# A change to a kernel

A Trainium2 kernel in Tile for eight cores. Each change is traced through the code before it is run; then its result is given, and at the end why.

## The inputs

From the reference program:

~~~python
kernel_name = 'mk_decoder_postln_d1_seqx_r8_07e46f'
~~~

The reference program's inputs, by name, type and shape, before any split over the cores:

~~~text
x: bfloat16 [4, 256, 256]
ctx_1024: bfloat16 [4, 256, 128]
L0_attn_w_qkv: bfloat16 [6144, 256]
L0_attn_w_o: bfloat16 [256, 2048]
L0_xattn_Wq: bfloat16 [128, 128]
L0_xattn_bq: bfloat16 [128]
L0_xattn_Wk: bfloat16 [128, 128]
L0_xattn_bk: bfloat16 [128]
L0_ffn_weight: bfloat16 [256, 256]
L0_ffn_gate_w: bfloat16 [8, 256]
L0_ffn_A_w: bfloat16 [8, 16, 256]
L0_ffn_B_w: bfloat16 [8, 256, 16]
~~~

## The kernel

This version passes the check below.

~~~python
import functools
import numpy as np
import ml_dtypes
import concourse.bass as bass
from concourse import mybir
from concourse.masks import make_identity
from concourse.libnrt import (
    PhysicalAddress,
    get_dma_mask_from_physical,
    logical_to_physical_core_id,
    TRN2_NUM_CORES_PER_NODE,
)
from concourse.kernels.custom_comms.operand import DstId, remote_transfer
BF = mybir.dt.bfloat16
F = mybir.dt.float32
AF = mybir.ActivationFunctionType
ALU = mybir.AluOpType
AX = mybir.AxisListType
NODE = TRN2_NUM_CORES_PER_NODE
EPS = 1e-5
NEG = -1e30
HEADS = 4
CHIP = [list(range(8))]
@functools.cache
def phys_of(node_id):
    return [logical_to_physical_core_id(lg, node_id, trn_type="TRN2") for lg in range(NODE)]
def pick(mask, n, taken=0):
    free = [e for e in range(16) if (mask & ~taken) >> e & 1][:n]
    assert len(free) == n, (hex(mask), hex(taken), n)
    return sum(1 << e for e in free)
def input_shard_spec():
    return {
        "x": ("core_a", None, None),
        "ctx_1024": (("core_a", "core_b"), None, None),
        "L0_attn_w_o": (None, ("core_b", "hbm")),
    }
def rope_tables():
    inv = (1.0 / 10000.0 ** (np.arange(0, 128, 2, dtype=np.float32) / 128)).astype(np.float32)
    ang = np.arange(256, dtype=np.float32)[None, :] * np.concatenate([inv, inv])[:, None]
    return np.concatenate([np.cos(ang), np.sin(ang)], axis=1).astype(ml_dtypes.bfloat16)
def mask_tables():
    i = np.arange(128)[:, None]
    c = np.arange(128)[None, :]
    ok0 = (c <= i) & (c > i - 64)
    ok1 = ok0 | ((i < 64) & (c > 64 + i))
    z = np.float32(0.0)
    return np.concatenate([np.where(o, z, np.float32(NEG)) for o in (ok0, ok1)], axis=1).astype(ml_dtypes.bfloat16)
ORDER_A = """
XT0 XT1 eXT0:D eXT1:D Tq0 Tk0 eTq0:D eTk0:A Tq1 Pq01 eTq1:A Pq00 eq01:D Tk1 eq00:A Pk00 eTk1:D Pk01 mq00:D
ek00:A Pq11 mq01:D ek01:A CT rq01:D Pq10 rq00:P eCT:A mk00:D Tv eq11:A mk01:D CP eq10:A eTv:D Pk11 rk01:P
eCP:A Pk10 rk00:D ek11:A mq11:D CE mq10:P ek10:A M0 cmax M1 S0 mk10:D cexp mk11:D V1 N0 V0 rk10:P eV1:A V3
rq10:D E0a N1 M2 rq11:P V2 eV0:A rk11:D cnorm E0b M3 FI S1 E1a eV3:D n0:P eV2:A TW N2 E1b MIX FF N3 E2a CM
n1:P eTW:D TP0 E2b eFF:D E3a TP1 n2:P eTP0:D eTP1:D O0 E3b n3a:D O1 LO eO0:A TP2 n3b:D TP3a eO1:A Y0 eTP2:D
eCM:A eTP3a:D TP3b O2 eTP3b:D O3a eO2:A O3b Y1 eO3b:D eO3a:A Y2 eLO Y3 FS B0 yp0:D yp1:A
"""
ORDER_B = """
eFS:A eB0:A B1 B2 eB1:D eB2:A
"""
def kernel(tc, ins, outs):
    nc = tc.nc
    PE, ACT, DVE, POOL, SP = nc.tensor, nc.scalar, nc.vector, nc.gpsimd, nc.sync
    w = ins["L0_attn_w_qkv"]
    x = ins["x"][:, :, :].flatten_outer_dims()
    wo = ins["L0_attn_w_o"][:, :]
    ctx = ins["ctx_1024"][:, :, :].flatten_outer_dims()
    out = outs[0][:, :, :].flatten_outer_dims()
    with (
        tc.tile_pool(name="sb", bufs=1) as sb,
        tc.tile_pool(name="ps", bufs=1, space=bass.MemoryType.PSUM) as ps,
    ):
        def tp(name="tp"):
            return ps.tile([128, 1024], BF, name=name, tag="tp", bufs=2)
        def mm(name="mm"):
            return ps.tile([128, 512], F, name=name, tag="mm", bufs=6)
        def S(name, shape, dt=BF):
            return sb.tile(shape, dt, name=name)
        def warm(n=1):
            acc = mm("warm")
            for _ in range(n):
                PE.matmul(acc[:], hot[:, 0:128], hot[:], start=True, stop=True)
        one = S("one", [1, 256])
        DVE.memset(one[:], 1.0)
        hot = S("hot", [128, 512])
        DVE.memset(hot[:], 0.0)
        rope = S("rope", [128, 2, 256])
        xn = S("xn", [128, 4, 256])
        wn = S("wn", [128, 12, 256])
        ctxn = S("ctxn", [128, 2, 128])
        mask = S("mask", [128, 256])
        won = S("won", [128, 2, 512])
        fwn = S("fwn", [128, 2, 256])
        an = S("an", [128, 256])
        gn = S("gn", [8, 256])
        bn = S("bn", [128, 2, 8, 16])
        xo = S("xo", [128, 256])
        wqk = S("wqk", [128, 2, 128])
        bqk = S("bqk", [1, 256])
        def load_w(eng, j, i, t, n):
            eng.dma_start(
                wn[:, 4 * i + t : 4 * i + t + n, :],
                w[bass.ds(j * 512 + 2048 * i + 128 * t, 128 * n), :].rearrange("(t p) d -> p t d", p=128),
            )
        with tc.manual_schedule(engines={mybir.EngineType.SP, mybir.EngineType.Activation, mybir.EngineType.Pool}):
            SP.dma_start(xn[:], x.rearrange("(t p) d -> p t d", p=128))
            SP.dma_start(ctxn[:], ctx.rearrange("(t p) d -> p t d", p=128))
            ja = ACT.partition_id() % 4
            js = SP.partition_id() % 4
            load_w(ACT, ja, 0, 0, 2)
            load_w(ACT, ja, 1, 0, 2)
            load_w(ACT, ja, 1, 2, 2)
            ACT.preload_act_table_set("natural_log_exp_and_others")
            load_w(SP, js, 0, 2, 2)
            SP.dma_start(rope[:], nc.inline_tensor(rope_tables(), name="rope_tab")[:, :].rearrange("p (a n) -> p a n", a=2))
            load_w(SP, js, 2, 0, 4)
            SP.dma_start(mask[:], nc.inline_tensor(mask_tables(), name="mask_tab")[:, :])
            SP.dma_start(won[:], wo.rearrange("(t p) i -> p t i", p=128))
            SP.dma_start(fwn[:], ins["L0_ffn_weight"][:, :].rearrange("(t p) h -> p t h", p=128))
            SP.dma_start(an[:], ins["L0_ffn_A_w"][:, :, :].flatten_outer_dims())
            SP.dma_start(gn[:], ins["L0_ffn_gate_w"][:, :])
            for t in range(2):
                SP.dma_start(bn[:, t], ins["L0_ffn_B_w"][:, t * 128 : t * 128 + 128, :].rearrange("e p r -> p e r"))
            SP.dma_start(xo[:], x[bass.ds(js * 128, 128), :])
            idn = S("idn", [128, 128])
            make_identity(nc, idn[:])
            POOL.dma_start(wqk[:, 0, :], ins["L0_xattn_Wq"][:, :])
            POOL.dma_start(wqk[:, 1, :], ins["L0_xattn_Wk"][:, :])
            POOL.dma_start(bqk[:, 0:128], ins["L0_xattn_bq"][:].rearrange("(o p) -> o p", o=1))
            POOL.dma_start(bqk[:, 128:256], ins["L0_xattn_bk"][:].rearrange("(o p) -> o p", o=1))
            cen = S("cen", [128, 2, 2, 256])
            C = cen[:, 0]
            IC = cen[:, 1]
            DVE.memset(cen[:, 0], -1.0 / 256)
            DVE.memset(cen[:, 1], -2.0 / 256)
            for a in range(2):
                for t in range(2):
                    DVE.tensor_scalar(cen[:, a, t, t * 128 : t * 128 + 128], idn[:], -(a + 1.0) / 256, None, ALU.add)
            bigU = S("bigU", [128, 2, 512])
            every = S("every", [128, 8, 256])
            POOL.tensor_scalar(bigU[:, :, 256:512], C, EPS**0.5, None, ALU.mult)
            POOL.memset(every[:], 0.0)
        xT = S("xT", [128, 2, 512])
        wT = S("wT", [128, 3, 2, 512])
        qk = S("qk", [128, 2, 2, 2, 512])
        tt1 = S("tt1", [128, 2, 2, 2, 1024])
        qr = S("qr", [128, 2, 2, 2, 512])
        v = S("v", [128, 4, 512])
        vm = S("vm", [128, 2, 512])
        woT = S("woT", [128, HEADS, 256])
        yp = S("yp", [128, 4, 2, 128])
        zr = S("zr", [128, 4, 2, 128])
        fin = S("fin", [128, 256])
        oT = S("oT", [128, HEADS, 512])
        nmax = S("nmax", [128, 4, 4], F)
        ssum = S("ssum", [128, 4, 4], F)
        srec = S("srec", [128, 4, 4], F)
        pe_ = S("pexp", [128, 4, 4, 128])
        pn = S("pnrm", [128, 4, 4, 128])
        pT = S("pT", [128, 4, 4, 128])
        ps_of = {}
        copy_on = {"A": ACT.copy, "D": DVE.tensor_copy}
        eng_of = {"D": DVE, "P": POOL}
        def pe_xt(k):
            pt = ps_of["XT", k] = tp()
            for t in range(4):
                PE.transpose(pt[:, t * 128 : t * 128 + 128], xn[:, t, k * 128 : k * 128 + 128], idn[:])
        def ev_xt(e, k):
            copy_on[e](xT[:, k, :], ps_of["XT", k][:, 0:512])
        def pe_tw(i, hp):
            pt = ps_of["T", i, hp] = tp()
            for k in range(2):
                for t in range(2):
                    dst = pt[:, k * 256 : k * 256 + 256].rearrange("p (a h f) -> p h a f", h=2, a=2)[:, t]
                    PE.transpose(dst, wn[:, 4 * i + 2 * hp + t, k * 128 : k * 128 + 128], idn[:])
        def ev_tw(e, i, hp):
            copy_on[e](wT[:, i, :, hp * 256 : hp * 256 + 256], ps_of["T", i, hp][:, 0:512].rearrange("p (k n) -> p k n", k=2))
        def pe_tv():
            pt = ps_of["Tv"] = tp()
            for k in range(2):
                for t in range(4):
                    o = (k * 4 + t) * 128
                    PE.transpose(pt[:, o : o + 128], wn[:, 8 + t, k * 128 : k * 128 + 128], idn[:])
        def ev_tv(e):
            copy_on[e](wT[:, 2].rearrange("p k n -> p (k n)"), ps_of["Tv"][:])
        def pe_proj(i, hp, a):
            acc = ps_of["P", i, hp, a] = mm()
            for k in range(2):
                o = hp * 256 + a * 128
                PE.matmul(acc[:], wT[:, i, k, o : o + 128], xT[:, k, :], start=k == 0, stop=k == 1)
        def ev_proj(e, i, hp, a):
            acc, dst, sc = ps_of["P", i, hp, a], qk[:, i, hp, a, :], 128.0**-0.5 if i == 0 else 1.0
            if e == "A":
                ACT.activation(dst, acc[:], AF.Copy, scale=sc)
            else:
                DVE.tensor_scalar(dst, acc[:], sc, None, ALU.mult)
        def rope_mul(e, i, hp, s):
            src = qk[:, i, hp].rearrange("p a (b n) -> p (a b) n", b=2)
            dst = tt1[:, i, hp].rearrange("p s (g n) -> p s g n", n=256)
            eng_of[e].tensor_tensor(dst[:, s], src, rope[:, s : s + 1, :].broadcast_to([128, 4, 256]), ALU.mult)
        def rope_add(e, i, hp, a):
            t = tt1[:, i, hp].rearrange("p s (a n) -> p s a n", a=2)
            eng_of[e].tensor_tensor(qr[:, i, hp, a], t[:, 0, a], t[:, 1, 1 - a], ALU.add if a else ALU.subtract)
        def pe_v(t):
            acc = ps_of["V", t] = mm()
            for k in range(2):
                PE.matmul(acc[:], xT[:, k, t * 128 : t * 128 + 128], wT[:, 2, k, :], start=k == 0, stop=k == 1)
        def ev_v(e, t):
            copy_on[e](v[:, t, :], ps_of["V", t][:])
        def mix_v():
            vv = v[:].rearrange("p (b t) n -> p b t n", t=2)
            SP.dma_start(vm[64:128], vv[64:128, :, 0, :])
            SP.dma_start(vm[0:64], vv[0:64, :, 1, :])
        def pe_wo():
            pt = ps_of["TW"] = tp()
            for h in range(HEADS):
                for t in range(2):
                    PE.transpose(pt[:, h * 256 + t * 128 : h * 256 + t * 128 + 128], won[:, t, h * 128 : h * 128 + 128], idn[:])
        def ev_wo(e):
            copy_on[e](woT[:].rearrange("p h n -> p (h n)"), ps_of["TW"][:])
        ctxT = S("ctxT", [128, 512])
        cq = S("cq", [128, 2, 256])
        cmax = S("cmax", [128, 2], F)
        csum = S("csum", [128, 2], F)
        crec = S("crec", [128, 2], F)
        cexp = S("cexp", [128, 2, 256])
        catt = S("catt", [128, 2, 256])
        mT = S("mT", [128, 2, 256])
        ffn = S("ffn", [128, 2, 392])
        lb = S("lb", [128, 256])
        bigF = S("bigF", [128, 2, 392])
        def pe_ctx():
            pt = ps_of["CT"] = tp()
            for t in range(2):
                PE.transpose(pt[:, t * 128 : t * 128 + 128], ctxn[:, t, :], idn[:])
                PE.transpose(pt[:, 256 + t * 128 : 256 + t * 128 + 128], wqk[:, t, :], idn[:])
        def ev_ctx(e):
            copy_on[e](ctxT[:], ps_of["CT"][:, 0:512])
        def pe_cq():
            acc = ps_of["CP"] = mm()
            for t in range(2):
                dst = acc[:, t * 256 : t * 256 + 256]
                PE.matmul(dst, ctxT[:, 256 + t * 128 : 384 + t * 128], ctxT[:, 0:256], start=True, stop=False)
                PE.matmul(dst, bqk[:, t * 128 : t * 128 + 128], one[:], start=False, stop=True)
        def ev_cq(e):
            copy_on[e](cq[:].rearrange("p t n -> p (t n)"), ps_of["CP"][:])
        def pe_energy():
            acc = ps_of["CE"] = mm()
            for t in range(2):
                PE.matmul(acc[:, t * 256 : t * 256 + 256], cq[:, 0, t * 128 : t * 128 + 128], cq[:, 1, :], start=True, stop=True)
        def ctx_max():
            DVE.tensor_reduce(cmax[:], ps_of["CE"][:].rearrange("p (t n) -> p t n", t=2), AX.X, ALU.max, negate=True)
        def ctx_exp():
            for t in range(2):
                ACT.activation(
                    cexp[:, t, :], ps_of["CE"][:, t * 256 : t * 256 + 256], AF.Exp, bias=cmax[:, t : t + 1], accum_out=csum[:, t : t + 1]
                )
        def ctx_norm():
            DVE.reciprocal(crec[:], csum[:])
            for t in range(2):
                DVE.scalar_tensor_tensor(catt[:, t, :], cexp[:, t, :], crec[:, t : t + 1], IC[:, t, :], ALU.mult, ALU.add)
        def pe_map():
            acc = ps_of["CM"] = mm()
            for o in range(2):
                for t in range(2):
                    PE.matmul(acc[:, o * 256 : o * 256 + 256], C[:, t, o * 128 : o * 128 + 128], catt[:, t, :], start=t == 0, stop=t == 1)
        def ev_map(e):
            copy_on[e](mT[:].rearrange("p t n -> p (t n)"), ps_of["CM"][:])
        def pe_ffn():
            acc = ps_of["FF"] = mm()
            for o in range(2):
                dst = acc[:, o * 256 : o * 256 + 256]
                for t in range(2):
                    PE.matmul(dst, fwn[:, t, o * 128 : o * 128 + 128], C[:, t, :], start=t == 0, stop=t == 1)
        def add_identity():
            for t in range(2):
                blk = fwn[:, t, t * 128 : t * 128 + 128]
                POOL.tensor_tensor(blk, blk, idn[:], ALU.add)
        def ev_ffn(e):
            copy_on[e](ffn[:, :, 136:392], ps_of["FF"][:].rearrange("p (t n) -> p t n", t=2))
        def pe_ag():
            pt = ps_of["FS"] = tp()
            for o in range(2):
                PE.transpose(pt[:, o * 136 : o * 136 + 128], an[:, o * 128 : o * 128 + 128], idn[:])
                PE.transpose(pt[:, o * 136 + 128 : o * 136 + 136], gn[:, o * 128 : o * 128 + 128], idn[0:8, 0:8])
        def ev_ag(e):
            copy_on[e](ffn[:, :, 0:136], ps_of["FS"][:, 0:272].rearrange("p (t n) -> p t n", t=2))
        def pe_lora():
            acc = ps_of["LO"] = mm()
            for t in range(2):
                PE.matmul(acc[:, 0:256], bn[:, t].rearrange("p e r -> p (e r)"), C[:, t, :], start=t == 0, stop=t == 1)
        def ev_lora():
            ACT.activation(lb[:], ps_of["LO"][:, 0:256], AF.Copy, scale=16.0)
        def pe_big(n):
            acc = ps_of["B", n] = mm()
            if n == 0:
                for o in range(2):
                    for t in range(2):
                        PE.matmul(acc[:, o * 256 : o * 256 + 256], mT[:, t, o * 128 : o * 128 + 128], C[:, t, :], start=t == 0, stop=t == 1)
            else:
                o = n - 1
                for t in range(2):
                    PE.matmul(acc[:, 0:392], mT[:, t, o * 128 : o * 128 + 128], ffn[:, t, :], start=t == 0, stop=t == 1)
        def ev_big(e, n):
            if n == 0:
                copy_on[e](bigU[:, :, 0:256], ps_of["B", 0][:].rearrange("p (t n) -> p t n", t=2))
            else:
                copy_on[e](bigF[:, n - 1, :], ps_of["B", n][:, 0:392])
        def pe_mask(h):
            ps_of["S", h] = mm("S")
            m2 = mask[:].rearrange("p (o n) -> p o n", o=1).broadcast_to([128, 2, 256])
            PE.matmul(ps_of["S", h][:], idn[:], m2, start=True, stop=False, skip_group_check=True)
        def pe_scores(hp):
            g = dict(start=False, stop=True, skip_group_check=True)
            for o, qa, qn, ka, kn, c in ((0, 0, 128, 0, 128, 0), (0, 128, 128, 128, 64, 128), (0, 128, 64, 64, 64, 192), (64, 192, 64, 192, 64, 192)):
                for b in range(2):
                    for a in range(2):
                        for hl in range(2):
                            P = slice(hl * 64, hl * 64 + 64)
                            q = qr[P, 0, hp, a, b * 256 + qa : b * 256 + qa + qn]
                            kk = qr[P, 1, hp, a, b * 256 + ka : b * 256 + ka + kn]
                            PE.matmul(ps_of["S", 2 * hp + hl][o : o + qn, b * 256 + c : b * 256 + c + kn], q, kk, **g)
        def row_max(h):
            DVE.tensor_reduce(nmax[:, h], ps_of["S", h][:].rearrange("p (t n) -> p t n", t=4), AX.X, ALU.max, negate=True)
        def exps(h, ts):
            for t in ts:
                ACT.activation(
                    pe_[:, h, t, :],
                    ps_of["S", h][:, t * 128 : t * 128 + 128],
                    AF.Exp,
                    bias=nmax[:, h, t : t + 1],
                    accum_out=ssum[:, h, t : t + 1],
                )
        def normalize(e, h, ts):
            n = slice(ts[0], ts[-1] + 1)
            DVE.reciprocal(srec[:, h, n], ssum[:, h, n])
            if e == "P":
                POOL.tensor_tensor(
                    pn[:, h], pe_[:, h], srec[:, h].rearrange("p (t o) -> p t o", o=1).broadcast_to([128, 4, 128]), ALU.mult
                )
            else:
                for t in ts:
                    DVE.tensor_scalar(pn[:, h, t, :], pe_[:, h, t, :], srec[:, h, t : t + 1], None, ALU.mult)
        def pe_pt(h, ts):
            pt = ps_of["TP", h, ts[0]] = tp("pT")
            for t in ts:
                PE.transpose(pt[:, t * 128 : t * 128 + 128], pn[:, h, t, :], idn[:])
        def ev_pt(e, h, ts):
            n = slice(ts[0] * 128, ts[-1] * 128 + 128)
            copy_on[e](pT[:, h].rearrange("p t n -> p (t n)")[:, n], ps_of["TP", h, ts[0]][:, n])
        def pe_o(h, bs):
            acc = ps_of["O", h, bs[0]] = mm("O")
            hs = slice(h * 128, h * 128 + 128)
            for b in bs:
                o0 = b * 256
                pa, pb = pT[:, h, 2 * b, :], pT[:, h, 2 * b + 1, :]
                va, vb = v[:, 2 * b, hs], v[:, 2 * b + 1, hs]
                PE.matmul(acc[:, o0 : o0 + 128], va, pa, start=True, stop=True)
                PE.matmul(acc[:, o0 + 128 : o0 + 192], vm[:, b, hs], pb[:, 0:64], start=True, stop=True)
                PE.matmul(acc[:, o0 + 192 : o0 + 256], vb, pb[:, 64:128], start=True, stop=True)
        def ev_o(e, h, bs):
            n = slice(bs[0] * 256, bs[-1] * 256 + 256)
            copy_on[e](oT[:, h, n], ps_of["O", h, bs[0]][:, n])
        def pe_y(h):
            for t in range(2):
                if h == 0:
                    ps_of["Y", t] = mm("Y")
                PE.matmul(ps_of["Y", t][:], woT[:, h, t * 128 : t * 128 + 128], oT[:, h, :], start=h == 0, stop=h == HEADS - 1)
        def ev_y(e, t):
            copy_on[e](yp[:, :, t, :], ps_of["Y", t][:].rearrange("p (c n) -> p c n", c=4))
        def send_y(cc, sem):
            for arm in tc.SwitchCoreId([mybir.EngineType.Pool], n=4 * NODE):
                lg, psrc = arm.logical % NODE, arm.pa.phys
                tab = phys_of(arm.node_id_4 & 1)
                me = lg % 4
                taken, tr = 0, []
                for i in range(4):
                    pd = tab[lg - me + i]
                    m = pick(get_dma_mask_from_physical(psrc, pd), 4, taken)
                    taken |= m
                    pa = PhysicalAddress.from_phys(pd)
                    tr.append(
                        remote_transfer(
                            dst_ids=[DstId(rid=pa.rid, pnc=pa.pnc)], dma_engine_mask=m, remote_sem=sem.sem, src=yp[:, i], dst=zr[:, me]
                        )
                    )
                cc.remote_dma_fused(tr)
        all4 = (0, 1, 2, 3)
        tasks = {"W": warm, "MIX": mix_v, "Tv": pe_tv, "eTv": ev_tv, "TW": pe_wo, "eTW": ev_wo, "CT": pe_ctx, "eCT": ev_ctx}
        tasks |= {"CP": pe_cq, "eCP": ev_cq, "CE": pe_energy, "cmax": ctx_max, "cexp": ctx_exp, "cnorm": ctx_norm, "CM": pe_map}
        tasks |= {"eCM": ev_map, "FI": add_identity, "FF": pe_ffn, "eFF": ev_ffn, "FS": pe_ag, "eFS": ev_ag, "LO": pe_lora, "eLO": ev_lora}
        for n in range(4):
            tasks |= {f"V{n}": (pe_v, n), f"eV{n}": (ev_v, n), f"M{n}": (pe_mask, n), f"N{n}": (row_max, n), f"Y{n}": (pe_y, n)}
            tasks |= {f"E{n}a": (exps, n, (0, 1)), f"E{n}b": (exps, n, (2, 3))}
            tasks |= {f"n{n}": (normalize, n, all4), f"TP{n}": (pe_pt, n, all4), f"eTP{n}": (ev_pt, n, all4)}
            tasks |= {f"O{n}": (pe_o, n, (0, 1)), f"eO{n}": (ev_o, n, (0, 1))}
            for i, p in enumerate("ab"):
                ts = (2 * i, 2 * i + 1)
                tasks |= {f"n{n}{p}": (normalize, n, ts), f"TP{n}{p}": (pe_pt, n, ts), f"eTP{n}{p}": (ev_pt, n, ts)}
                tasks |= {f"O{n}{p}": (pe_o, n, (i,)), f"eO{n}{p}": (ev_o, n, (i,))}
        for n in range(3):
            tasks |= {f"B{n}": (pe_big, n), f"eB{n}": (ev_big, n)}
        for n in range(2):
            tasks |= {f"XT{n}": (pe_xt, n), f"eXT{n}": (ev_xt, n), f"S{n}": (pe_scores, n), f"yp{n}": (ev_y, n)}
            for i, c in enumerate("qk"):
                tasks |= {f"T{c}{n}": (pe_tw, i, n), f"eT{c}{n}": (ev_tw, i, n)}
                for a in range(2):
                    tasks |= {f"P{c}{n}{a}": (pe_proj, i, n, a), f"e{c}{n}{a}": (ev_proj, i, n, a)}
                    tasks |= {f"m{c}{n}{a}": (rope_mul, i, n, a), f"r{c}{n}{a}": (rope_add, i, n, a)}
        def issue(order):
            for item in order.split():
                name, _, e = item.partition(":")
                t = tasks[name]
                f, args = (t[0], t[1:]) if isinstance(t, tuple) else (t, ())
                f(*([e] if e else []), *args)
        epsq = S("epsq", [128, 1], F)
        DVE.memset(epsq[:], EPS * EPS)
        ET = mybir.EngineType
        with tc.collective(replica_groups=CHIP, shared_outs=[zr[:], every[:]], sems=3) as cc, tc.manual_schedule(
            engines={ET.PE, ET.Activation, ET.DVE, ET.Pool}
        ):
            s1, s2, s3 = cc.sems
            warm(5)
            issue(ORDER_A)
            send_y(cc, s1)
            issue(ORDER_B)
            zps = [mm("z"), mm("z")]
            for t in range(2):
                PE.matmul(zps[t][:, 0:128], xo[:, t * 128 : t * 128 + 128], idn[:], start=True, stop=False)
            cc.wait_inc(s1, 16, acquire=[zr[:]])
            zT = S("zT", [128, 2, 128])
            for t, copy in ((0, DVE.tensor_copy), (1, ACT.copy)):
                for p in range(4):
                    PE.matmul(zps[t][:, 0:128], idn[:], zr[:, p, t, :], start=False, stop=p == 3)
                copy(zT[:, t, :], zps[t][:, 0:128])
            f1 = mm("f1")
            f2 = mm("f2")
            for t in range(2):
                PE.matmul(f1[:], zT[:, t, :], bigU[:, t, :], start=t == 0, stop=t == 1)
            for t in range(2):
                PE.matmul(f2[:, 0:392], zT[:, t, :], bigF[:, t, :], start=t == 0, stop=False, skip_group_check=True)
            junk = S("junk", [128, 512])
            su = S("su", [128, 8], F)
            ACT.activation(junk[:], f1[:], AF.Square, accum_out=su[:, 0:1])
            gt = f2[:, 128:136]
            mx = S("mx", [128, 8], F)
            DVE.max(mx[:], gt)
            msk = S("msk", [128, 8], F)
            DVE.tensor_scalar(msk[:], gt, mx[:, 1:2], NEG, ALU.is_lt, ALU.mult)
            gm = S("gm", [128, 8], F)
            DVE.scalar_tensor_tensor(gm[:], gt, mx[:, 0:1], msk[:], ALU.subtract, ALU.add)
            v2 = S("v2", [128, 4], F)
            ACT.activation(v2[:, 1:2], su[:, 0:1], AF.Ln, scale=1.0 / 256, bias=epsq[:])
            ACT.activation(v2[:, 2:3], v2[:, 1:2], AF.Exp, scale=-0.5)
            e2 = S("e2", [128, 1], F)
            DVE.tensor_scalar(e2[:], su[:, 0:1], EPS / 256, EPS**3, ALU.mult, ALU.add)
            ge = S("ge", [128, 8], F)
            gs = S("gs", [128, 1], F)
            ACT.activation(ge[:], gm[:], AF.Exp, scale=v2[:, 2:3], accum_out=gs[:])
            rs = S("rs", [128, 1], F)
            DVE.reciprocal(rs[:], gs[:])
            tt = S("tt", [128, 8, 16])
            DVE.scalar_tensor_tensor(
                tt[:],
                f2[:, 0:128].rearrange("p (e r) -> p e r", e=8),
                rs[:],
                ge[:].rearrange("p (e o) -> p e o", o=1).broadcast_to([128, 8, 16]),
                ALU.mult,
                ALU.mult,
            )
            pt = tp("tT")
            PE.transpose(pt[:, 0:128], tt[:].rearrange("p e r -> p (e r)"), idn[:])
            tT = S("tT", [128, 128])
            DVE.tensor_copy(tT[:], pt[:, 0:128])
            PE.matmul(f2[:, 136:392], tT[:], lb[:], start=False, stop=True, skip_group_check=True)
            ACT.activation(junk[:, 0:256], f2[:, 136:392], AF.Square, accum_out=su[:, 1:2])
            v3 = S("v3", [128, 4], F)
            ACT.activation(v3[:, 1:2], su[:, 1:2], AF.Ln, scale=1.0 / 256, bias=e2[:])
            ACT.activation(v3[:, 2:3], v3[:, 1:2], AF.Exp, scale=-0.5)
            ACT.activation(fin[:], f2[:, 136:392], AF.Copy, scale=v3[:, 2:3])
            for arm in tc.SwitchCoreId([mybir.EngineType.Pool], n=4 * NODE):
                lg, psrc = arm.logical % NODE, arm.pa.phys
                tab = phys_of(arm.node_id_4 & 1)
                me = lg % 8
                pd = tab[lg - me]
                pa = PhysicalAddress.from_phys(pd)
                m = pick(get_dma_mask_from_physical(psrc, pd), 16 if me < 4 else 8)
                cc.remote_dma_fused(
                    [
                        remote_transfer(
                            dst_ids=[DstId(rid=pa.rid, pnc=pa.pnc)], dma_engine_mask=m, remote_sem=(s2 if me < 4 else s3).sem, src=fin[:], dst=every[:, me]
                        )
                    ]
                )
                if me == 0:
                    cc.wait_inc(s2, 4 * 16, acquire=[every[:, 0:4]])
                    cc.wait_inc(s3, 4 * 8, acquire=[every[:, 4:8]])
        SP.dma_start(out[0:512].rearrange("(r p) d -> p r d", p=128), every[:, 0:4])
        ACT.dma_start(out[512:1024].rearrange("(r p) d -> p r d", p=128), every[:, 4:8])
~~~

## The check

Each version is built for the chip and then run in the instruction-level simulator with its race detector on. The run must end, and the outputs must be finite and agree with the reference within bounds. A version can fail by a data race, a semaphore race, a deadlock, NaN or inf, wrong values, a read of memory that it has not written, or a refusal by the build. The simulator fills memory that was never written with NaN and refuses most reads of bytes that still belong to an earlier tile. Tile gives a tile its slot at its first write; tiles of one tag take their slots in the order in which the code first writes them, while other ready work may be reordered; a deadlock over slots is found when the kernel is built.

## Change 1, to the kernel above

~~~diff
--- before.py
+++ after.py
@@ -44,14 +44,15 @@
     ok0 = (c <= i) & (c > i - 64)
     ok1 = ok0 | ((i < 64) & (c > 64 + i))
     z = np.float32(0.0)
-    return np.concatenate([np.where(o, z, np.float32(NEG)) for o in (ok0, ok1)], axis=1).astype(ml_dtypes.bfloat16)
+    m = np.concatenate([np.where(o, z, np.float32(NEG)) for o in (ok0, ok1)], axis=1)
+    return np.concatenate([m, np.roll(m, 64, axis=0)], axis=1).astype(ml_dtypes.bfloat16)
 ORDER_A = """
 XT0 XT1 eXT0:D eXT1:D Tq0 Tk0 eTq0:D eTk0:A Tq1 Pq01 eTq1:A Pq00 eq01:D Tk1 eq00:A Pk00 eTk1:D Pk01 mq00:D
 ek00:A Pq11 mq01:D ek01:A CT rq01:D Pq10 rq00:P eCT:A mk00:D Tv eq11:A mk01:D CP eq10:A eTv:D Pk11 rk01:P
-eCP:A Pk10 rk00:D ek11:A mq11:D CE mq10:P ek10:A M0 cmax M1 S0 mk10:D cexp mk11:D V1 N0 V0 rk10:P eV1:A V3
-rq10:D E0a N1 M2 rq11:P V2 eV0:A rk11:D cnorm E0b M3 FI S1 E1a eV3:D n0:P eV2:A TW N2 E1b MIX FF N3 E2a CM
-n1:P eTW:D TP0 E2b eFF:D E3a TP1 n2:P eTP0:D eTP1:D O0 E3b n3a:D O1 LO eO0:A TP2 n3b:D TP3a eO1:A Y0 eTP2:D
-eCM:A eTP3a:D TP3b O2 eTP3b:D O3a eO2:A O3b Y1 eO3b:D eO3a:A Y2 eLO Y3 FS B0 yp0:D yp1:A
+eCP:A Pk10 rk00:D ek11:A mq11:D CE mq10:P ek10:A M0 cmax S0 mk10:D cexp mk11:D V1 N0 V0 rk10:P eV1:A V3 rq10:D
+X0 E0 N1 M1 rq11:P V2 eV0:A rk11:D X1 cnorm FI S1 E1 eV3:D Z0:P n0:P eV2:A R0 TW N2 MIXa MIXb FF N3 X2 E2 CM
+Z1:P n1:P eTW:D X3 R1 TP0 eFF:D E3a TP1 Z2:P n2:P eTP0:D R2 eTP1:D O0 E3b n3a:D O1 LO eO0:A TP2 n3b:D TP3a
+eO1:A Y0 eTP2:D eCM:A eTP3a:D TP3b O2 eTP3b:D O3a eO2:A O3b Y1 eO3b:D eO3a:A Y2 eLO Y3 FS B0 yp0:D yp1:A
 """
 ORDER_B = """
 eFS:A eB0:A B1 B2 eB1:D eB2:A
@@ -86,7 +87,7 @@
         xn = S("xn", [128, 4, 256])
         wn = S("wn", [128, 12, 256])
         ctxn = S("ctxn", [128, 2, 128])
-        mask = S("mask", [128, 256])
+        mask = S("mask", [128, 2, 256])
         won = S("won", [128, 2, 512])
         fwn = S("fwn", [128, 2, 256])
         an = S("an", [128, 256])
@@ -112,7 +113,7 @@
             load_w(SP, js, 0, 2, 2)
             SP.dma_start(rope[:], nc.inline_tensor(rope_tables(), name="rope_tab")[:, :].rearrange("p (a n) -> p a n", a=2))
             load_w(SP, js, 2, 0, 4)
-            SP.dma_start(mask[:], nc.inline_tensor(mask_tables(), name="mask_tab")[:, :])
+            SP.dma_start(mask[:], nc.inline_tensor(mask_tables(), name="mask_tab")[:, :].rearrange("p (a n) -> p a n", a=2))
             SP.dma_start(won[:], wo.rearrange("(t p) i -> p t i", p=128))
             SP.dma_start(fwn[:], ins["L0_ffn_weight"][:, :].rearrange("(t p) h -> p t h", p=128))
             SP.dma_start(an[:], ins["L0_ffn_A_w"][:, :, :].flatten_outer_dims())
@@ -150,8 +151,10 @@
         zr = S("zr", [128, 4, 2, 128])
         fin = S("fin", [128, 256])
         oT = S("oT", [128, HEADS, 512])
-        nmax = S("nmax", [128, 4, 4], F)
+        nmax = S("nmax", [128, 4, 4])
         ssum = S("ssum", [128, 4, 4], F)
+        hs1 = S("hs1", [128, 4, 4, 64])
+        hs2 = S("hs2", [128, 4, 4, 32])
         srec = S("srec", [128, 4, 4], F)
         pe_ = S("pexp", [128, 4, 4, 128])
         pn = S("pnrm", [128, 4, 4, 128])
@@ -205,10 +208,9 @@
                 PE.matmul(acc[:], xT[:, k, t * 128 : t * 128 + 128], wT[:, 2, k, :], start=k == 0, stop=k == 1)
         def ev_v(e, t):
             copy_on[e](v[:, t, :], ps_of["V", t][:])
-        def mix_v():
-            vv = v[:].rearrange("p (b t) n -> p b t n", t=2)
-            SP.dma_start(vm[64:128], vv[64:128, :, 0, :])
-            SP.dma_start(vm[0:64], vv[0:64, :, 1, :])
+        def mix_v(t):
+            p = slice(64 - 64 * t, 128 - 64 * t)
+            SP.dma_start(vm[p], v[:].rearrange("p (b t) n -> p b t n", t=2)[p, :, t, :])
         def pe_wo():
             pt = ps_of["TW"] = tp()
             for h in range(HEADS):
@@ -304,41 +306,47 @@
                 copy_on[e](bigU[:, :, 0:256], ps_of["B", 0][:].rearrange("p (t n) -> p t n", t=2))
             else:
                 copy_on[e](bigF[:, n - 1, :], ps_of["B", n][:, 0:392])
-        def pe_mask(h):
-            ps_of["S", h] = mm("S")
-            m2 = mask[:].rearrange("p (o n) -> p o n", o=1).broadcast_to([128, 2, 256])
-            PE.matmul(ps_of["S", h][:], idn[:], m2, start=True, stop=False, skip_group_check=True)
+        def pe_mask(hp):
+            L, U = slice(0, 64), slice(64, 128)
+            for hl, parts in ((0, ((L, L), (U, U))), (1, ((L, U), (U, L)))):
+                acc = ps_of["S", 2 * hp + hl] = mm("S")
+                for n, (src, dst) in enumerate(parts):
+                    m2 = mask[src, hl : hl + 1, :].broadcast_to([64, 2, 256])
+                    PE.matmul(acc[dst], idn[src, src], m2, start=n == 0, stop=False, skip_group_check=True)
         def pe_scores(hp):
             g = dict(start=False, stop=True, skip_group_check=True)
-            for o, qa, qn, ka, kn, c in ((0, 0, 128, 0, 128, 0), (0, 128, 128, 128, 64, 128), (0, 128, 64, 64, 64, 192), (64, 192, 64, 192, 64, 192)):
-                for b in range(2):
-                    for a in range(2):
+            for b in range(2):
+                for a in range(2):
+                    for q0, k0, kn, c in ((0, 0, 128, 0), (64, 0, 128, 0), (128, 128, 64, 128), (192, 128, 128, 128), (128, 64, 64, 192)):
                         for hl in range(2):
                             P = slice(hl * 64, hl * 64 + 64)
-                            q = qr[P, 0, hp, a, b * 256 + qa : b * 256 + qa + qn]
-                            kk = qr[P, 1, hp, a, b * 256 + ka : b * 256 + ka + kn]
-                            PE.matmul(ps_of["S", 2 * hp + hl][o : o + qn, b * 256 + c : b * 256 + c + kn], q, kk, **g)
+                            q = qr[P, 0, hp, a, b * 256 + q0 : b * 256 + q0 + 64]
+                            kk = qr[P, 1, hp, a, b * 256 + k0 : b * 256 + k0 + kn]
+                            PE.matmul(ps_of["S", 2 * hp + hl][q0 % 128 : q0 % 128 + 64, b * 256 + c : b * 256 + c + kn], q, kk, **g)
         def row_max(h):
             DVE.tensor_reduce(nmax[:, h], ps_of["S", h][:].rearrange("p (t n) -> p t n", t=4), AX.X, ALU.max, negate=True)
-        def exps(h, ts):
+        def pe_shift(h):
+            m = nmax[:, h].rearrange("p (t o) -> p t o", o=1).broadcast_to([128, 4, 128])
+            PE.matmul(ps_of["S", h][:], idn[:], m, start=False, stop=True, skip_group_check=True)
+        def exps(h):
+            ACT.activation(pe_[:, h].rearrange("p t n -> p (t n)"), ps_of["S", h][:], AF.Exp)
+        def exps_sum(h, ts):
             for t in ts:
-                ACT.activation(
-                    pe_[:, h, t, :],
-                    ps_of["S", h][:, t * 128 : t * 128 + 128],
-                    AF.Exp,
-                    bias=nmax[:, h, t : t + 1],
-                    accum_out=ssum[:, h, t : t + 1],
-                )
-        def normalize(e, h, ts):
+                ACT.activation(pe_[:, h, t, :], ps_of["S", h][:, t * 128 : t * 128 + 128], AF.Exp, accum_out=ssum[:, h, t : t + 1])
+        def fold(e, h):
+            eng_of[e].tensor_tensor(hs1[:, h], pe_[:, h, :, 0:64], pe_[:, h, :, 64:128], ALU.add)
+            eng_of[e].tensor_tensor(hs2[:, h], hs1[:, h, :, 0:32], hs1[:, h, :, 32:64], ALU.add)
+        def row_rec(h):
+            DVE.tensor_reduce(ssum[:, h], hs2[:, h], AX.X, ALU.add)
+            DVE.reciprocal(srec[:, h], ssum[:, h])
+        def normalize(e, h):
+            bc = srec[:, h].rearrange("p (t o) -> p t o", o=1).broadcast_to([128, 4, 128])
+            eng_of[e].tensor_tensor(pn[:, h], pe_[:, h], bc, ALU.mult)
+        def normalize_half(e, h, ts):
             n = slice(ts[0], ts[-1] + 1)
             DVE.reciprocal(srec[:, h, n], ssum[:, h, n])
-            if e == "P":
-                POOL.tensor_tensor(
-                    pn[:, h], pe_[:, h], srec[:, h].rearrange("p (t o) -> p t o", o=1).broadcast_to([128, 4, 128]), ALU.mult
-                )
-            else:
-                for t in ts:
-                    DVE.tensor_scalar(pn[:, h, t, :], pe_[:, h, t, :], srec[:, h, t : t + 1], None, ALU.mult)
+            for t in ts:
+                DVE.tensor_scalar(pn[:, h, t, :], pe_[:, h, t, :], srec[:, h, t : t + 1], None, ALU.mult)
         def pe_pt(h, ts):
             pt = ps_of["TP", h, ts[0]] = tp("pT")
             for t in ts:
@@ -384,22 +392,22 @@
                     )
                 cc.remote_dma_fused(tr)
         all4 = (0, 1, 2, 3)
-        tasks = {"W": warm, "MIX": mix_v, "Tv": pe_tv, "eTv": ev_tv, "TW": pe_wo, "eTW": ev_wo, "CT": pe_ctx, "eCT": ev_ctx}
+        tasks = {"W": warm, "MIXa": (mix_v, 0), "MIXb": (mix_v, 1), "Tv": pe_tv, "eTv": ev_tv, "TW": pe_wo, "eTW": ev_wo, "CT": pe_ctx, "eCT": ev_ctx}
         tasks |= {"CP": pe_cq, "eCP": ev_cq, "CE": pe_energy, "cmax": ctx_max, "cexp": ctx_exp, "cnorm": ctx_norm, "CM": pe_map}
         tasks |= {"eCM": ev_map, "FI": add_identity, "FF": pe_ffn, "eFF": ev_ffn, "FS": pe_ag, "eFS": ev_ag, "LO": pe_lora, "eLO": ev_lora}
         for n in range(4):
-            tasks |= {f"V{n}": (pe_v, n), f"eV{n}": (ev_v, n), f"M{n}": (pe_mask, n), f"N{n}": (row_max, n), f"Y{n}": (pe_y, n)}
-            tasks |= {f"E{n}a": (exps, n, (0, 1)), f"E{n}b": (exps, n, (2, 3))}
-            tasks |= {f"n{n}": (normalize, n, all4), f"TP{n}": (pe_pt, n, all4), f"eTP{n}": (ev_pt, n, all4)}
+            tasks |= {f"V{n}": (pe_v, n), f"eV{n}": (ev_v, n), f"N{n}": (row_max, n), f"Y{n}": (pe_y, n)}
+            tasks |= {f"E{n}a": (exps_sum, n, (0, 1)), f"E{n}b": (exps_sum, n, (2, 3)), f"E{n}": (exps, n), f"X{n}": (pe_shift, n)}
+            tasks |= {f"n{n}": (normalize, n), f"Z{n}": (fold, n), f"R{n}": (row_rec, n), f"TP{n}": (pe_pt, n, all4), f"eTP{n}": (ev_pt, n, all4)}
             tasks |= {f"O{n}": (pe_o, n, (0, 1)), f"eO{n}": (ev_o, n, (0, 1))}
             for i, p in enumerate("ab"):
                 ts = (2 * i, 2 * i + 1)
-                tasks |= {f"n{n}{p}": (normalize, n, ts), f"TP{n}{p}": (pe_pt, n, ts), f"eTP{n}{p}": (ev_pt, n, ts)}
+                tasks |= {f"n{n}{p}": (normalize_half, n, ts), f"TP{n}{p}": (pe_pt, n, ts), f"eTP{n}{p}": (ev_pt, n, ts)}
                 tasks |= {f"O{n}{p}": (pe_o, n, (i,)), f"eO{n}{p}": (ev_o, n, (i,))}
         for n in range(3):
             tasks |= {f"B{n}": (pe_big, n), f"eB{n}": (ev_big, n)}
         for n in range(2):
-            tasks |= {f"XT{n}": (pe_xt, n), f"eXT{n}": (ev_xt, n), f"S{n}": (pe_scores, n), f"yp{n}": (ev_y, n)}
+            tasks |= {f"XT{n}": (pe_xt, n), f"eXT{n}": (ev_xt, n), f"S{n}": (pe_scores, n), f"M{n}": (pe_mask, n), f"yp{n}": (ev_y, n)}
             for i, c in enumerate("qk"):
                 tasks |= {f"T{c}{n}": (pe_tw, i, n), f"eT{c}{n}": (ev_tw, i, n)}
                 for a in range(2):
~~~

### Trace

1. The hunks, in order.
 - `mask_tables`: the table grows from [128,256] to [128,512]; the second half is the first rolled by 64 rows.
 - `ORDER_A`: M0/M1 become head-pair tasks; X (shift), Z (fold) and R (row_rec) appear; MIX splits in two.
 - `mask` tile and its DMA become [128,2,256].
 - `nmax` becomes bf16; `hs1` and `hs2` are new.
 - `mix_v(t)` does one DMA per call.
 - `pe_mask(hp)`: two PSUM tiles (tag "mm"), four 64-row matmuls, `start=n == 0`.
 - `pe_scores`: 64×64 tiles.
 - `pe_shift`, `exps`, `exps_sum`, `fold`, `row_rec`, `normalize`, `normalize_half`.
 - The `tasks` dictionary follows.

2. Mask table. `np.roll(m, 64, axis=0)` puts m[64..127] in rows 0..63. For hl=1, the part (L, U) moves rolled rows 0..63 to `acc[64:128]`, which are m[64..127]; (U, L) moves m[0..63] to `acc[0:64]`. Both heads get the same mask. `mask[src, hl : hl + 1, :]` is [64,1,256], broadcast to [64,2,256], 512 columns, one bank. The DMA's `p (a n) -> p a n` with a=2 gives [128,2,256] on both sides, so the shapes agree.

3. Score coverage. The tuples write rows 0-63 cols 0-127, rows 64-127 cols 0-127, rows 0-63 cols 128-191 (q 128.., k 128..), rows 64-127 cols 128-255 (q 192.., k 128..255), and rows 0-63 cols 192-255 (k 64..127). Compared with the old blocks (128 rows at col 128 with k 128..191; rows 0-63 at 192 with k 64..; rows 64-127 at 192 with k 192..), the same products are formed. Every column has its mask and both `a` halves.

4. Do the flags in `pe_mask` start each half cleanly? For hl=0 the first matmul writes `acc[0:64]` with start=True, the second `acc[64:128]` with start=False. The Trainium skill (PSUM) says a `first_mm` matmul clears bits over the whole bank, but only on the 32-partition quadrants that it writes. So quadrants 0 and 1 are cleared; quadrants 2 and 3 keep the bits of the slot's earlier tile. The six "mm" slots were used by `warm` and by eight projections, each writing 128 partitions and 512 columns, so those bits are set. The second matmul then adds onto the old tile's data in partitions 64..127. That spoils the scores of half the rows, either as wrong sums or as a use of the earlier tile's bytes. This is a fault by the stated rule; how the simulator names it is not printed.

5. Row tiles. The (U, U) mask write to head 0 comes from rows 64-127 and lands in quadrants 2-3; head 0's scores for q0=64 come from rows 0-63 into the same quadrants. The skill says that two TensorE writes from different row tiles into one bank × quadrant collide when simultaneous. In issue order, LL, UU, LU, UL, then scores (0,hl0), (0,hl1), (64,hl0). The third score needs array tile (0,64), last held by LU, whose 512 columns were started after UU's 512. The starts are therefore spaced by nearly a full stream, though the drain end is not closed by any printed line. It remains a possible collision only.

6. Shift and exp. `pe_shift(h)` reads bf16 `nmax[:, h]` through a step-0 last dimension as a moving operand of 512 columns and adds the negated maximum. `N0` precedes `X0`, `X0` precedes `E0`; likewise `N1`/`X1`/`E1` and `N2`/`X2`/`E2`. For head 3, `N3 X2 E2 CM ... X3 ... E3a` also has `N3` first. Rounding of the maximum cancels because numerator and denominator share it. The max reduction into bf16 is not an addition, so it accumulates nothing.

7. Slots of "mm". `M1` takes two tiles while S0, S1, V1, V0 and V3 may be live. V1 leaves by `eV1:A`, before `E0` on ACT; `E0` needs `X0`, which PE issues before `M1`; then `eV0:A` follows. No PE work after `M1` is needed for these, so no cycle appears.

8. New readers of `srec`. Who writes it before the first read? `normalize(e, h)` now holds only:
 `bc = srec[:, h].rearrange(...).broadcast_to([128, 4, 128])`
 `eng_of[e].tensor_tensor(pn[:, h], pe_[:, h], bc, ALU.mult)`.
 The reciprocal moved to `row_rec`: `DVE.reciprocal(srec[:, h], ssum[:, h])`, task R.

9. Run the order string for head 0: `... S1 E1 eV3:D Z0:P n0:P eV2:A R0 TW ...`. `issue` walks `order.split()` left to right and calls each function at once. So the program order is fold(P,0), then normalize(P,0), then row_rec(0). `n0` is traced before `R0`. Tile takes its RAW and WAR edges from the accesses traced so far, so `n0` gets no edge from the reciprocal; instead `R0`'s write of `srec[:, 0]` becomes a write after `n0`'s read and waits for it.

10. Could anything else have written `srec` earlier? The only writers are `row_rec` and `normalize_half`. `normalize_half` is used for n3a and n3b, much later. No memset touches `srec`; `S("srec", ...)` only names the tile. At `n0` the tile has had no write at all, so by Tile's rule it has not even received a slot.

11. Head 1: `Z1:P n1:P eTW:D X3 R1`: n1 reads `srec[:, 1]` before R1 writes it. Head 2: `Z2:P n2:P eTP0:D R2`: the same. Head 3 is in order, because `exps_sum` fills `ssum` and `normalize_half` computes the reciprocal itself. Three of four heads read before the write.

12. Could the POOL queue run `n0` later and so meet the value? Program order per engine is pinned by `manual_schedule` for Pool, and the recorded WAR makes `R0` follow `n0`. So no schedule lets the read see the reciprocal.

13. Remaining places. `fold` sums 128→64→32 per group, `row_rec` reduces 32 to an fp32 [128,4]; shapes agree. `mix_v(0)` covers partitions 64-127 with t=0 and `mix_v(1)` partitions 0-63 with t=1, as before; both follow eV0..eV3. `hs1` and `hs2` add 768 bytes per partition; the total is far below the limit.

14. Weighing: the read of `srec` at `n0` is certain on every schedule and is met during attention, before any output is compared. The uncleared quadrants from step 4 start earlier, but as a wrong sum they would show only at the comparison; if treated as old-tile bytes they bring the same kind of failure. NaN would be the visible effect if the read were let through. The forecast is a failure by reading memory never written.

Verdict before the run: it reads memory that it has not written, or goes out of bounds (chance of passing: 3 in 100).

### Result

The version read memory that it had not written, or went out of bounds.

~~~text
concourse.bass_interp.WorkerFailure: Worker process crashed during simulation: 1 (exit code 1), 2 (exit code 1), 3 (exit code 1), 4 (exit code 1), 5 (exit code 1), 6 (exit code 1), 7 (exit code 1), 8 (exit code 1)
Worker 1 raised RuntimeError: Attempt to read data for psum tensor S_308 (id: 20) accessed memory that's potentially conflicting with
- mm_257 (line 75, id: 12)
(The other workers' errors are in this exception's `raised`, and on stderr.)
~~~

## Trying a fix

Step 4 found it: S_308 is a pe_mask tile, and its start=False half adds onto bytes of mm_257, the slot's earlier tile. Each half needs its own start. Steps 8 to 12 found a second fault: n0, n1 and n2 read srec before R0, R1 and R2 write it.

~~~diff
--- before.py
+++ after.py
@@ -51,6 +51,6 @@
 ek00:A Pq11 mq01:D ek01:A CT rq01:D Pq10 rq00:P eCT:A mk00:D Tv eq11:A mk01:D CP eq10:A eTv:D Pk11 rk01:P
 eCP:A Pk10 rk00:D ek11:A mq11:D CE mq10:P ek10:A M0 cmax S0 mk10:D cexp mk11:D V1 N0 V0 rk10:P eV1:A V3 rq10:D
-X0 E0 N1 M1 rq11:P V2 eV0:A rk11:D X1 cnorm FI S1 E1 eV3:D Z0:P n0:P eV2:A R0 TW N2 MIXa MIXb FF N3 X2 E2 CM
-Z1:P n1:P eTW:D X3 R1 TP0 eFF:D E3a TP1 Z2:P n2:P eTP0:D R2 eTP1:D O0 E3b n3a:D O1 LO eO0:A TP2 n3b:D TP3a
+X0 E0 N1 M1 rq11:P V2 eV0:A rk11:D X1 cnorm FI S1 E1 eV3:D Z0:P eV2:A R0 n0:P TW N2 MIXa MIXb FF N3 X2 E2 CM
+Z1:P eTW:D X3 R1 n1:P TP0 eFF:D E3a TP1 Z2:P eTP0:D R2 n2:P eTP1:D O0 E3b n3a:D O1 LO eO0:A TP2 n3b:D TP3a
 eO1:A Y0 eTP2:D eCM:A eTP3a:D TP3b O2 eTP3b:D O3a eO2:A O3b Y1 eO3b:D eO3a:A Y2 eLO Y3 FS B0 yp0:D yp1:A
 """
@@ -311,7 +311,7 @@
             for hl, parts in ((0, ((L, L), (U, U))), (1, ((L, U), (U, L)))):
                 acc = ps_of["S", 2 * hp + hl] = mm("S")
-                for n, (src, dst) in enumerate(parts):
+                for src, dst in parts:
                     m2 = mask[src, hl : hl + 1, :].broadcast_to([64, 2, 256])
-                    PE.matmul(acc[dst], idn[src, src], m2, start=n == 0, stop=False, skip_group_check=True)
+                    PE.matmul(acc[dst], idn[src, src], m2, start=True, stop=False, skip_group_check=True)
         def pe_scores(hp):
             g = dict(start=False, stop=True, skip_group_check=True)
~~~

Each mask half now overwrites its own two quadrants, and its start leaves the other half's bits set, so scores add onto the mask. Each normalize follows its reciprocal; R and n stay in program order after Z, so no wait cycle appears, and no tile is added. The remaining risks are a simulator that clears written-bits more widely than two quadrants, the row tiles of step 5, and bf16 rounding in fold. These leave a pass more likely than not. Chance of passing: 80 in 100.

The patched version failed with a data race.

~~~text
concourse.bass_interp.WorkerRaceCondition: Worker process crashed during simulation: 1 (exit code 1), 2 (exit code 1), 3 (exit code 1), 4 (exit code 1), 5 (exit code 1), 6 (exit code 1), 7 (exit code 1), 8 (exit code 1)
Worker 1 raised bass_rust.PsumBankConflict: PSUM bank conflict (core 0): PE WRITE(S_308) and the earlier PE WRITE(S_308) both use PSUM bank 2, partitions 64-95, and nothing orders them: the earlier instruction is PE instruction #130 and engine PE is only synchronized with PE instructions through #114. PSUM collision: two Tensor Engine matmuls from different row tiles (stationary operands at SBUF partitions 64 and 0, tiling mode 64x64) write the same PSUM bank quadrant (partitions 64-127 and 64-127) without ordering. The PE array runs different row tiles of one tiling mode concurrently; on trn2 [cut]
[cut]
~~~

### A second try, on top of the first

The first try cured the read of mm_257's bytes; another fault that it hid now shows, the one step 5 left as possible. The message names two PE writes to S_308 in bank 2, partitions 64-127, from row tiles at SBUF partitions 64 and 0, 64x64 mode, unordered: the earlier is #130, and PE is synchronized only through #114. The rest is cut. For head 0, pe_mask's part (U, U) multiplies from rows 64-127 into acc[64:128], while pe_scores takes head 0's operands from P, rows 0-63, into the same partitions. That pair is likely the one meant. Head 1 has the mirrored slip: (L, U) and (U, L) include rows 0-63, its scores only 64-127. Each head's mask must come from its scores' rows; the rolled table supplies the crossed half.

~~~diff
--- before.py
+++ after.py
@@ -309,8 +309,8 @@
         def pe_mask(hp):
             L, U = slice(0, 64), slice(64, 128)
-            for hl, parts in ((0, ((L, L), (U, U))), (1, ((L, U), (U, L)))):
+            for hl, parts in ((0, ((L, L), (L, U))), (1, ((U, U), (U, L)))):
                 acc = ps_of["S", 2 * hp + hl] = mm("S")
-                for src, dst in parts:
-                    m2 = mask[src, hl : hl + 1, :].broadcast_to([64, 2, 256])
+                for r, (src, dst) in enumerate(parts):
+                    m2 = mask[src, r : r + 1, :].broadcast_to([64, 2, 256])
                     PE.matmul(acc[dst], idn[src, src], m2, start=True, stop=False, skip_group_check=True)
         def pe_scores(hp):
~~~

Every 64-row write to a head's bank now comes from one row tile: rows 0-63 for heads 0 and 2, rows 64-127 for heads 1 and 3. The uncrossed part reads the plain table, the crossed part the rolled one, whose rows 0-63 hold m[64..127] and rows 64-127 hold m[0..63]. Counts and slots stay. What remains is the change from 64-row tiles to the 128-row pe_shift, which follows row_max, and bf16 rounding; both look mild. Chance of passing: 84 in 100.

The patched version passed the check.

The run confirms that no fault within the check's reach remains; the patched version was not run on a chip. It cures both faults the messages showed. Moving `n0`, `n1` and `n2` behind `R0`, `R1` and `R2` rests on the printed order alone, since no run tested it apart. What is given up is small: the two mask halves of one head no longer use different row tiles. That head 0 was the one named stays a reading.

## Why change 1 failed

Two rules of the Trainium skill's PSUM page decide the case. First, `first_mm` clears written-bits only in the quadrants that its own output touches; the halves are different quadrants, so a start on each clears nothing of the other.

Second, different row tiles may not write one bank × quadrant at the same time, and software has to keep them apart. Within one tile, queue order is all that Tile gives two TensorE accesses to a bank, and it does not make row tiles of one mode wait for each other. A later start is no order either.

Before the change one 128-row matmul with `start=True` wrote each head's whole mask tile: it cleared all four quadrants, and it was no 64-row tile beside the scores.

By the same page a chip would add the mask and scores of the accumulating half to stale data, silently; a row-tile collision, where the two writes do overlap, gives an error or wrong sums: harm (not run).

The trace in hindsight. The forecast named the right kind of failure by a wrong ranking: step 4 held the cause of the first message, and step 14 put `srec` first.

Step 14 named two ways in which step 4's fault could show. The second held, as bytes of an earlier tile: the simulator stopped at an S tile, and `M0` stands before `n0`, so the `srec` read was not what stopped the run.
Step 13, "add 768 bytes per partition": false; `hs1` is 2048 bytes and `hs2` 1024, so 3072.
Step 4, "by `warm` and by eight projections", leaves out CP and CE.
Step 5, "It remains a possible collision only": false for the check, which refuses the pair because nothing orders it. The spacing of starts that the step worked out is no order. Whether the writes would overlap on a chip no run shows.

Steps 9 to 11 name a further fault by order (`n0:P` before `R0`); no run shows it, and the patched version has R0, R1 and R2 before n0, n1 and n2. Step 10's slot claim applies the check's own rule on first writes; step 12's pinned order rests on a guess about `manual_schedule`, which nothing printed explains. A program was built, which settles step 7's cycle.

To carry over. When one PSUM tile is filled by several matmuls on different partition halves, check that every 32-partition quadrant is covered by a `start=True` before any accumulating write, since one start clears only the quadrants it writes; then check that all the partial-row matmuls of one tiling mode into one bank × quadrant come from one row tile, or are ordered by more than the queue.
